# Attention row-max pass: the near-diagonal corner term moved from an accumulating matmul on TensorE into the VectorE reduction, with its constant tile, scratch tile and semaphores

A Trainium2 kernel in raw Bass, reviewed for correctness before it was run.

## The reference

~~~python
import numpy as np
import jax
import jax.numpy as jnp
def _softmax(x, axis=-1):
    return jax.nn.softmax(x, axis=axis)
def _gelu(x):
    return jax.nn.gelu(x, approximate=True)
def _silu(x):
    return jax.nn.silu(x)
def _sigmoid(x):
    return jax.nn.sigmoid(x)
def _layernorm(x, axis=-1, eps=1e-05):
    m = jnp.mean(x, axis=axis, keepdims=True)
    v = jnp.var(x, axis=axis, keepdims=True)
    return (x - m) / jnp.sqrt(v + eps)
def _scatter_add(tgt, idx, src, axis=0):
    return tgt.at[idx].add(src)
def _segment_sum(src, seg, n):
    return jax.ops.segment_sum(src, seg, n)
kernel_name = 'mk_seq_postln_d1_jaxref_r8_49c300'
def setup_inputs(seed: int=0):
    np.random.seed(seed)
    _w = jnp.asarray
    def _L0_attn_setup():
        import math
        import jax, jax.numpy as jnp
        import numpy as np
        D_MODEL = 128
        NUM_HEADS = 16
        HEAD_DIM = D_MODEL // NUM_HEADS
        B, T = (4, 256)
        def _get_slopes(n_heads: int) -> np.ndarray:
            def pow2_slopes(n):
                start = 2 ** (-2 ** (-(math.log2(n) - 3)))
                return [start * start ** i for i in range(n)]
            if math.log2(n_heads).is_integer():
                return np.array(pow2_slopes(n_heads), dtype=np.float32)
            closest = 2 ** math.floor(math.log2(n_heads))
            slopes = pow2_slopes(closest)
            slopes += pow2_slopes(2 * closest)[0::2][:n_heads - closest]
            return np.array(slopes[:n_heads], dtype=np.float32)
        key = jax.random.key(seed)
        ks = jax.random.split(key, 6)
        init = 0.02
        return {'x': jax.random.normal(ks[0], (B, T, D_MODEL), dtype=jnp.float32), 'wq': jax.random.normal(ks[1], (D_MODEL, D_MODEL), dtype=jnp.float32) * init, 'wk': jax.random.normal(ks[2], (D_MODEL, D_MODEL), dtype=jnp.float32) * init, 'wv': jax.random.normal(ks[3], (D_MODEL, D_MODEL), dtype=jnp.float32) * init, 'wo': jax.random.normal(ks[4], (D_MODEL, D_MODEL), dtype=jnp.float32) * init, 'bo': jnp.zeros((D_MODEL,), dtype=jnp.float32)}
    _L0_attn_in = _L0_attn_setup()
    def _L0_ffn_setup():
        import jax, jax.numpy as jnp
        import numpy as np
        D_IN, D_HID = (128, 512)
        def _ternary(key, shape):
            return jax.random.randint(key, shape, -1, 2).astype(jnp.float32)
        def _tlin(x, w, s):
            return jnp.einsum('bsi,oi->bso', x, w) * s
        key = jax.random.key(seed)
        ks = jax.random.split(key, 12)
        inv = lambda fan: 1.0 / np.sqrt(fan).astype(np.float32)
        return {'x': jax.random.normal(ks[0], (4, 256, D_IN), dtype=jnp.float32), 'w1_w': _ternary(ks[1], (D_HID, D_IN)), 'w1_s': jax.random.uniform(ks[2], (D_HID,), dtype=jnp.float32) * inv(D_IN), 'w2_w': _ternary(ks[3], (D_HID, D_IN)), 'w2_s': jax.random.uniform(ks[4], (D_HID,), dtype=jnp.float32) * inv(D_IN), 'h1_w': _ternary(ks[5], (D_HID, D_HID)), 'h1_s': jax.random.uniform(ks[6], (D_HID,), dtype=jnp.float32) * inv(D_HID), 'h2_w': _ternary(ks[7], (D_HID, D_HID)), 'h2_s': jax.random.uniform(ks[8], (D_HID,), dtype=jnp.float32) * inv(D_HID), 'w3_w': _ternary(ks[9], (D_IN, D_HID)), 'w3_s': jax.random.uniform(ks[10], (D_IN,), dtype=jnp.float32) * inv(D_HID)}
    _L0_ffn_in = _L0_ffn_setup()
    _d = {'L0_attn_x': _L0_attn_in['x'], 'L0_attn_wq': _L0_attn_in['wq'], 'L0_attn_wk': _L0_attn_in['wk'], 'L0_attn_wv': _L0_attn_in['wv'], 'L0_attn_wo': _L0_attn_in['wo'], 'L0_attn_bo': _L0_attn_in['bo'], 'L0_ffn_w1_w': _L0_ffn_in['w1_w'], 'L0_ffn_w1_s': _L0_ffn_in['w1_s'], 'L0_ffn_w2_w': _L0_ffn_in['w2_w'], 'L0_ffn_w2_s': _L0_ffn_in['w2_s'], 'L0_ffn_h1_w': _L0_ffn_in['h1_w'], 'L0_ffn_h1_s': _L0_ffn_in['h1_s'], 'L0_ffn_h2_w': _L0_ffn_in['h2_w'], 'L0_ffn_h2_s': _L0_ffn_in['h2_s'], 'L0_ffn_w3_w': _L0_ffn_in['w3_w'], 'L0_ffn_w3_s': _L0_ffn_in['w3_s']}
    _x0 = _d['L0_attn_x']
    _d['L0_attn_x'] = jax.random.normal(jax.random.fold_in(jax.random.key(seed), 1), (32, 256, 128), dtype=_x0.dtype)
    del _x0
    return _d
def reference(L0_attn_x, L0_attn_wq, L0_attn_wk, L0_attn_wv, L0_attn_wo, L0_attn_bo, L0_ffn_w1_w, L0_ffn_w1_s, L0_ffn_w2_w, L0_ffn_w2_s, L0_ffn_h1_w, L0_ffn_h1_s, L0_ffn_h2_w, L0_ffn_h2_s, L0_ffn_w3_w, L0_ffn_w3_s):
    def _L0_attn_ref(x, wq, wk, wv, wo, bo):
        import math
        import jax, jax.numpy as jnp
        import numpy as np
        D_MODEL = 128
        NUM_HEADS = 16
        HEAD_DIM = D_MODEL // NUM_HEADS
        B, T = (4, 256)
        def _get_slopes(n_heads: int) -> np.ndarray:
            def pow2_slopes(n):
                start = 2 ** (-2 ** (-(math.log2(n) - 3)))
                return [start * start ** i for i in range(n)]
            if math.log2(n_heads).is_integer():
                return np.array(pow2_slopes(n_heads), dtype=np.float32)
            closest = 2 ** math.floor(math.log2(n_heads))
            slopes = pow2_slopes(closest)
            slopes += pow2_slopes(2 * closest)[0::2][:n_heads - closest]
            return np.array(slopes[:n_heads], dtype=np.float32)
        Bx, Tx, _ = x.shape
        H, Dh = (NUM_HEADS, HEAD_DIM)
        scale = math.sqrt(Dh)
        q = (x @ wq.T).reshape(Bx, Tx, H, Dh).transpose(0, 2, 1, 3)
        k = (x @ wk.T).reshape(Bx, Tx, H, Dh).transpose(0, 2, 1, 3)
        v = (x @ wv.T).reshape(Bx, Tx, H, Dh).transpose(0, 2, 1, 3)
        attn = jnp.einsum('bhqd,bhkd->bhqk', q, k) / scale
        pos = jnp.arange(Tx)
        dist = -jnp.abs(pos[None, :] - pos[:, None]).astype(jnp.float32)
        slopes = jnp.asarray(_get_slopes(H))
        attn = attn + slopes[None, :, None, None] * dist[None, None, :, :]
        attn = jax.nn.softmax(attn, axis=-1)
        out = jnp.einsum('bhqk,bhkd->bhqd', attn, v)
        out = out.transpose(0, 2, 1, 3).reshape(Bx, Tx, H * Dh)
        return out @ wo.T + bo
    def _L0_ffn_ref(x, w1_w, w1_s, w2_w, w2_s, h1_w, h1_s, h2_w, h2_s, w3_w, w3_s):
        import jax, jax.numpy as jnp
        import numpy as np
        D_IN, D_HID = (128, 512)
        def _ternary(key, shape):
            return jax.random.randint(key, shape, -1, 2).astype(jnp.float32)
        def _tlin(x, w, s):
            return jnp.einsum('bsi,oi->bso', x, w) * s
        h = jax.nn.silu(_tlin(x, w1_w, w1_s)) * _tlin(x, w2_w, w2_s)
        h = jax.nn.gelu(_tlin(h, h1_w, h1_s), approximate=False)
        h = jax.nn.gelu(_tlin(h, h2_w, h2_s), approximate=False)
        return _tlin(h, w3_w, w3_s)
    x = L0_attn_x
    x = _layernorm(x + _L0_attn_ref(x, L0_attn_wq, L0_attn_wk, L0_attn_wv, L0_attn_wo, L0_attn_bo), axis=-1)
    x = _layernorm(x + _L0_ffn_ref(x, L0_ffn_w1_w, L0_ffn_w1_s, L0_ffn_w2_w, L0_ffn_w2_s, L0_ffn_h1_w, L0_ffn_h1_s, L0_ffn_h2_w, L0_ffn_h2_s, L0_ffn_w3_w, L0_ffn_w3_s), axis=-1)
    return x
_drawn_inputs = setup_inputs
def setup_inputs(seed=0):
    import zlib
    import numpy as np
    out = dict(_drawn_inputs(seed))
    spreads = {'L0_attn_bo': (0.0, 0.1)}
    factors = {'L0_attn_wq': 8.0,
     'L0_attn_wk': 8.0,
     'L0_attn_wv': 5.463,
     'L0_attn_wo': 5.554,
     'L0_ffn_w1_w': 8.0,
     'L0_ffn_w1_s': 8.0,
     'L0_ffn_w2_w': 8.0,
     'L0_ffn_w2_s': 8.0,
     'L0_ffn_h1_w': 8.0,
     'L0_ffn_h1_s': 8.0,
     'L0_ffn_h2_w': 8.0,
     'L0_ffn_h2_s': 8.0,
     'L0_ffn_w3_w': 8.0,
     'L0_ffn_w3_s': 8.0}
    for name, (base, spread) in spreads.items():
        noise = np.random.default_rng([zlib.crc32(name.encode()), seed]).standard_normal(out[name].shape)
        drawn = base * np.exp(spread * noise) if base else spread * noise
        out[name] = jnp.asarray(drawn.astype(out[name].dtype))
    for name, factor in factors.items():
        out[name] = (out[name] * factor).astype(out[name].dtype)
    return out
~~~

## The kernel before

This version passed the check below.

Parts that the change does not touch are left out, as marked.

~~~python
from contextlib import ExitStack
import numpy as np
import concourse.bass as bass
from concourse import mybir
F32 = mybir.dt.float32
F32R = mybir.dt.float32r
BF16 = mybir.dt.bfloat16
ACT = mybir.ActivationFunctionType
ALU = mybir.AluOpType
AX_X = mybir.AxisListType.X
AX_XY = mybir.AxisListType.XY
P = 128
BATCH = 32
SEQ = 256
D = 128
HEADS = 16
DH = D // HEADS
BLK = SEQ // P
HALF = HEADS // 2
GROUP = 4
VCOLS = 32
HID = 512
KT = HID // P
CHUNK = 512
CB = CHUNK // P
CHUNKS = BATCH * SEQ // CHUNK
EPS = 1e-5
N_PIECES = 8
DMA = 16
STACK = 3 * DH
MROW = P - 2
KA = MROW
STEPS_T = (MROW - STACK - 4) // BLK
CORNER = P - STEPS_T
QH, QL, KH, KL = range(4)
# ... lines 36 to 47 left out
A_BANK = [1 if h == 3 else (h - 4) % HEADS % 3 for h in range(HEADS)]
def a_released(b, h):
    before = [g for g in range(h - HEADS, h) if A_BANK[g % HEADS] == A_BANK[h]][-1]
    return b * HEADS + before + 1
def live(index, count):
    return not isinstance(index, int) or 0 <= index < count
def drive(eng, step, first, loop_from, loop_to, last, unroll):
    for t in range(first, loop_from):
        step(t, t % 2)
    with eng.Fori(0, (loop_to - loop_from) // unroll, 1) as i:
        for u in range(unroll):
            step(i * unroll + (loop_from + u), (loop_from + u) % 2)
    for t in range(loop_to, last + 1):
        step(t, t % 2)
def attention(nc, wts, x, xT, wqT, wkT, wvT, woT, bo, qscale, ident, corner, rows, x1_dram, qk_dram, raw_w, lo_max):
    slope = slopes()
    with ExitStack() as ctx:
        def sb(name, shape, dt=F32):
            return ctx.enter_context(nc.sbuf_tensor(name, shape, dt))
        def sem(name):
            return ctx.enter_context(nc.semaphore(name))
        wq_sb, wk_sb, wv_sb, wo_sb = (sb(n, [P, D]) for n in ("wq_sb", "wk_sb", "wv_sb", "wo_sb"))
        bo_sb = sb("bo_sb", [P, D])
        qscale_sb = sb("qscale_sb", [P, 1])
        id_sb = sb("id_sb", [P, P])
        idb_sb = sb("idb_sb", [P, P], BF16)
        corner_f = sb("corner_f", [P, CORNER])
        corner_sb = sb("corner_sb", [P, BLK, CORNER], BF16)
        rows_sb = sb("rows_sb", [P, 2, SEQ])
        minus_half = sb("minus_half", [P, BLK])
        qk_stack = [sb(f"qk_stack{i}", [P, 2, HEADS, SEQ], F32R) for i in range(2)]
        q_stack, k_stack = ([tile[:, n, :, :] for tile in qk_stack] for n in range(2))
        probs = sb("probs", [P, HALF, BLK * SEQ])
        v_aug = [sb(f"v_aug{i}", [P, BLK, HEADS, VCOLS]) for i in range(2)]
        xT_sb = [sb(f"xT_sb{i}", [P, SEQ]) for i in range(2)]
        qk_sb = sb("qk_sb", [P, 4, SEQ], F32R)
        x_sb = [sb(f"x_sb{i}", [P, BLK, D]) for i in range(2)]
        xb_sb = [sb(f"xb_sb{i}", [P, BLK, D]) for i in range(2)]
        negmax = sb("negmax", [P, 2, HALF, BLK])
        mrow_hi = [sb(f"mrow_hi{i}", [BLK * HALF, P], F32R) for i in range(2)]
        mrow_lo = [sb(f"mrow_lo{i}", [BLK * HALF, P], F32R) for i in range(2)]
        o_sb = sb("o_sb", [P, HEADS // GROUP, SEQ])
        recip = sb("recip", [P, BLK, HEADS])
        o_norm = sb("o_norm", [P, BLK, D])
        oT_sb = sb("oT_sb", [P, SEQ])
        res = [sb(f"res{i}", [P, BLK, D]) for i in range(2)]
        bn6 = sb("bn6", [P, BLK, 6])
        meanvar = [sb(f"meanvar{i}", [P, BLK, 2]) for i in range(2)]
        vareps = sb("vareps", [P, BLK])
        rstd = sb("rstd", [P, BLK])
        x1_sb = [sb(f"x1_sb{i}", [P, BLK, D]) for i in range(2)]
        raw = sb("raw", [P, 2, 2, HID])
        ps_a = [ctx.enter_context(nc.psum_tensor(f"ps_a{i}", [P, 512], F32)) for i in range(3)]
        ps_b = [ctx.enter_context(nc.psum_tensor(f"ps_b{i}", [P, 512], F32)) for i in range(2)]
        ps_o = ctx.enter_context(nc.psum_tensor("ps_o", [P, 2, SEQ], F32))
        ps_m = [ctx.enter_context(nc.psum_tensor(f"ps_m{i}", [P, 512], F32)) for i in range(2)]
        passed = {e: sem(f"passed_{e}") for e in ("sp", "dve", "pool")}
        qk_const_landed = sem("qk_const_landed")
        const_landed = sem("const_landed")
        const_set = sem("const_set")
        rows_landed = sem("rows_landed")
        rows_laid = sem("rows_laid")
        v_laid = sem("v_laid")
        xT_landed, x_landed = sem("xT_landed"), sem("x_landed")
        qk_done, qk_hi, qk_lo = sem("qk_done"), sem("qk_hi"), sem("qk_lo")
        spilled = sem("spilled")
        stacked = [sem(f"stacked{i}") for i in range(2)]
        v_done, v_copied = sem("v_done"), sem("v_copied")
        scores_a, max_done = sem("scores_a"), sem("max_done")
        mT_done, m_hi, m_lo = sem("mT_done"), sem("m_hi"), sem("m_lo")
        m_landed = [sem(f"m_landed{i}") for i in range(2)]
        scores_b, exp_done = sem("scores_b"), sem("exp_done")
        pv_done, o_copied = sem("pv_done"), sem("o_copied")
        o_turned, recip_done, normed = sem("o_turned"), sem("recip_done"), sem("normed")
        oT_done, oT_copied = sem("oT_done"), sem("oT_copied")
        wo_done, res_done = sem("wo_done"), sem("res_done")
        bn_done, stats_done = sem("bn_done"), sem("stats_done")
        eps_done, rstd_done = sem("eps_done"), sem("rstd_done")
        xb_done, x1_done, x1_stored = sem("xb_done"), sem("x1_done"), sem("x1_stored")
        raw_landed, raw_split = [sem(f"raw_landed{i}") for i in range(2)], sem("raw_split")
        raw_hi, lo_seen = sem("raw_hi"), sem("lo_seen")
        pieces = []
        for (hi, lo), src in zip(wts, raw_w):
            kt = hi.shape[1]
            for a in range(0, kt, 2):
                pieces.append((hi[:, a:min(a + 2, kt), :], lo[:, a:min(a + 2, kt), :],
                               src[:, a:min(a + 2, kt), :]))
        piece_step = [-2, -2, -1, -1, 0, 0, 1, 1]
        assert len(pieces) == N_PIECES == len(piece_step)
        def raw_piece(n):
            return raw[:, n % 2, 0:pieces[n][2].shape[1], 0:pieces[n][2].shape[2]]
        N_CONST, N_QK_CONST = 5, 3
        STEPS = dict(first=-2, loop_from=3, loop_to=BATCH - 3, last=BATCH, unroll=2)
        FIRST = STEPS["first"]
        block = ctx.enter_context(nc.Block())
        @block.sync
        def _(sp):
            sp.dma_start(xT_sb[0][:], xT[0]).then_inc(xT_landed, DMA)
            sp.dma_start(rows_sb[:], rows).then_inc(rows_landed, DMA)
            for dst, src in ((wq_sb, wqT), (wk_sb, wkT), (qscale_sb, qscale)):
                sp.dma_start(dst[:], src).then_inc(qk_const_landed, DMA)
            for dst, src in ((id_sb, ident), (corner_f, corner), (wv_sb, wvT), (wo_sb, woT), (bo_sb, bo)):
                sp.dma_start(dst[:], src).then_inc(const_landed, DMA)
            sp.wait_ge(xT_landed, DMA)
            sp.dma_start(xT_sb[1][:], xT[1]).then_inc(xT_landed, DMA)
            sp.dma_start(x_sb[0][:], x[0].rearrange("(a p) d -> p a d", p=P)).then_inc(x_landed, DMA)
            def stack(b, par, hf):
                heads = slice(hf * HALF, (hf + 1) * HALF)
                sp.dma_start(qk_stack[par][0:STACK, :, heads, :].bitcast(F32),
                             qk_dram[par, :, :, :, heads, :].rearrange("n r d h t -> (r d) n h t")).then_inc(stacked[hf], DMA)
            def spill(par):
                src = qk_sb[:].bitcast(F32)
                flat = qk_dram[par].rearrange("n r d h t -> (d h) (n r) t")
                sp.dma_start(flat[:, 1:5, :], src).then_inc(spilled, DMA)
                sp.dma_start(flat[:, 0:6:5, :], src[:, QH:KL:KH, :]).then_inc(spilled, DMA)
            def max_rows(b, par, hf):
                wait_apart(sp, m_lo, b * 2 + hf + 1, passed["sp"])
                for r, src in enumerate((mrow_hi[hf], mrow_lo[hf])):
                    dst = q_stack[par][MROW + r:MROW + r + 1, hf * HALF:(hf + 1) * HALF, :]
                    sp.dma_start(dst.bitcast(F32).rearrange("p h (b q) -> p (h b) q", b=BLK),
                                 src[:].bitcast(F32)).then_inc(m_landed[hf], DMA)
            def step(t, s):
# ... lines 170 to 183 left out
                if live(t + 2, BATCH):
                    wait_apart(sp, qk_lo, (t + 2) * 2 + 2, passed["sp"])
                    if live(t, BATCH):
                        wait_apart(sp, stacked[0], (t + 1) * DMA, passed["sp"])
                        wait_apart(sp, stacked[1], (t + 1) * DMA, passed["sp"])
                    spill(s)
                    wait_apart(sp, spilled, (t + 3) * 2 * DMA, passed["sp"])
                    if live(t, BATCH):
                        wait_apart(sp, scores_b, t * HEADS + HALF, passed["sp"])
                    if isinstance(t, int) and t < 0:
                        sp.wait_ge(rows_laid, 2 * (t + 3))
                    stack(t + 2, s, 0)
                if live(t + 1, BATCH):
                    max_rows(t + 1, 1 - s, 0)
                if live(t + 1, BATCH) and live(t, BATCH):
                    wait_apart(sp, xb_done, t, passed["sp"])
                    wait_apart(sp, x_landed, (t + 1) * DMA, passed["sp"])
                    sp.dma_start(x_sb[1 - s][:], x[t + 1].rearrange("(a p) d -> p a d", p=P)).then_inc(x_landed, DMA)
            drive(sp, step, **STEPS)
            sp.wait_ge(x1_done, BATCH)
            sp.wait_ge(x1_stored, (BATCH - 1) * DMA)
            sp.dma_start(x1_dram[BATCH - 1], x1_sb[(BATCH - 1) % 2][:]).then_inc(x1_stored, DMA)
            sp.wait_ge(x1_stored, BATCH * DMA)
        @block.tensor
        def _(pe):
            def add_corner(ps):
                out = ps[:].rearrange("p (b c) -> p b c", c=P)[:, 0:4:3, STEPS_T:P]
                return pe.matmul(out, idb_sb[:], corner_sb[:], start=False, stop=True, skip_group_check=True)
            def score_max(b, par, h):
                if h % HALF == 0:
                    wait(pe, stacked[h // HALF], (b + 1) * DMA)
                wait(pe, max_done, a_released(b, h))
                ps = ps_a[A_BANK[h]]
                for qb in range(BLK):
                    pe.matmul(ps[:, qb * SEQ:(qb + 1) * SEQ], q_stack[par][0:KA, h, qb * P:(qb + 1) * P],
                              k_stack[par][0:KA, h, :], start=(qb == 0), stop=False, skip_group_check=True)
            def score_exp(b, par, h):
                if h % HALF == 0:
                    wait(pe, m_landed[h // HALF], (b + 1) * 2 * DMA)
                wait(pe, exp_done, b * HEADS + h - 1)
                ps = ps_b[h % 2]
                for kb in range(BLK):
                    pe.matmul(ps[:, kb * SEQ:(kb + 1) * SEQ], k_stack[par][:, h, kb * P:(kb + 1) * P],
                              q_stack[par][:, h, :], start=(kb == 0), stop=False, skip_group_check=True)
            def pv(b, par, j):
                if j == 0:
                    wait(pe, v_copied, b + 1)
                wait(pe, exp_done, b * HEADS + GROUP * (j + 1))
                if j % 2 == 0:
                    wait(pe, o_copied, b * 2 + j // 2)
                for kb in range(BLK):
                    for g in range(GROUP):
                        h = j * GROUP + g
                        mm = pe.matmul(ps_o[VCOLS * g:VCOLS * (g + 1), j % 2, :],
                                       v_aug[par][:, kb, h, :], probs[:, h % HALF, kb * SEQ:(kb + 1) * SEQ],
                                       start=(kb == 0), stop=(kb == BLK - 1), skip_group_check=True)
                mm.then_inc(pv_done, 1)
            def turn_max(b, hf):
                wait(pe, max_done, b * HEADS + (hf + 1) * HALF)
                pe.transpose(ps_m[0][0:BLK * HALF, 0:P], negmax[:, hf, :, :].rearrange("p h a -> p (h a)"),
                             id_sb[:]).then_inc(mT_done, 1)
            def turn_o(b, qb):
                wait(pe, o_copied, b * 2 + 2)
                for j in range(HEADS // GROUP):
                    mm = pe.transpose(ps_m[qb][:, j * P:(j + 1) * P], o_sb[:, j, qb * P:(qb + 1) * P], id_sb[:])
                mm.then_inc(o_turned, 1)
            def step(t, s):
                if isinstance(t, int) and t == FIRST + 1:
                    pe.wait_ge(const_landed, N_CONST * DMA)
                    pe.wait_ge(const_set, 2)
                for k in range(HEADS):
                    if live(t + 1, BATCH):
                        score_max(t + 1, 1 - s, k)
                    if live(t, BATCH):
                        score_exp(t, s, k)
                    if live(t + 1, BATCH):
                        add_corner(ps_a[A_BANK[k]]).then_inc(scores_a, 1)
                    if live(t, BATCH):
                        add_corner(ps_b[k % 2]).then_inc(scores_b, 1)
                        if k >= 5 and k % GROUP == 1:
                            pv(t, s, k // GROUP - 1)
                    if k == 1 and live(t - 1, BATCH):
                        pv(t - 1, 1 - s, 3)
                    if k == 1 and live(t, BATCH):
                        wait(pe, m_lo, t * 2 + 1)
                        turn_max(t, 1)
                    if k == 2 and live(t + 1, BATCH):
                        wait(pe, xT_landed, (t + 2) * DMA)
                        if live(t - 2, BATCH):
                            wait(pe, res_done, t - 1)
                        elif live(t, BATCH):
                            wait(pe, v_copied, t + 1)
                        for tb in range(BLK):
                            mm = pe.matmul(ps_m[1][:, tb * D:(tb + 1) * D], xT_sb[1 - s][:, tb * P:(tb + 1) * P], wv_sb[:],
                                           start=True, stop=True)
                        mm.then_inc(v_done, 1)
                    if k == 3 and live(t + 2, BATCH):
                        wait(pe, xT_landed, (t + 3) * DMA)
                        if live(t, BATCH):
                            wait(pe, m_lo, t * 2 + 2)
                        else:
                            wait(pe, qk_lo, (t + 1) * 2 + 2)
                        if isinstance(t, int) and t == FIRST:
                            pe.wait_ge(qk_const_landed, N_QK_CONST * DMA)
                        for n, w in enumerate((wq_sb, wk_sb)):
                            mm = pe.matmul(ps_m[0][:, n * SEQ:(n + 1) * SEQ], w[:], xT_sb[s][:], start=True, stop=True)
                        mm.then_inc(qk_done, 1)
                    if k == 6 and live(t - 1, BATCH):
                        if live(t + 2, BATCH):
                            wait(pe, qk_lo, (t + 2) * 2 + 2)
                        elif live(t, BATCH):
# ... lines 295 to 304 left out
                    if k == 10 and live(t - 1, BATCH):
                        wait(pe, normed, (t - 1) * 2 + 2)
                        for qb in range(BLK):
                            mm = pe.transpose(ps_m[1][:, qb * P:(qb + 1) * P], o_norm[:, qb, :], id_sb[:])
                        mm.then_inc(oT_done, 1)
                    if k == 9 and live(t + 1, BATCH):
                        if live(t - 1, BATCH):
# ... lines 312 to 315 left out
                    if k == 12 and live(t - 1, BATCH):
                        wait(pe, oT_copied, t)
                        for qb in range(BLK):
                            mm = pe.matmul(ps_m[1][:, qb * D:(qb + 1) * D], oT_sb[:, qb * P:(qb + 1) * P], wo_sb[:],
                                           start=True, stop=True)
                        mm.then_inc(wo_done, 1)
            drive(pe, step, **STEPS)
        @block.scalar
        def _(act):
            def max_hi(b, hf):
                wait(act, mT_done, b * 2 + hf + 1)
                wait(act, m_landed[hf], b * 2 * DMA)
                nc.scalar.activation(mrow_hi[hf][:], ps_m[0][0:BLK * HALF, 0:P], ACT.Copy).then_inc(m_hi, 1)
            def copy_o(b, hf):
                wait(act, pv_done, b * 4 + hf * 2 + 2)
                wait(act, o_turned, b * 2)
                nc.scalar.activation(o_sb[:, 2 * hf:2 * hf + 2, :], ps_o[:], ACT.Copy).then_inc(o_copied, 1)
            def step(t, s):
                for k in range(HEADS):
                    if live(t, BATCH):
                        wait(act, scores_b, t * HEADS + k + 1)
                        if k % GROUP == 0:
                            wait(act, pv_done, t * 4 + k // GROUP - 1)
                        nc.scalar.activation(probs[:, k % HALF, :], ps_b[k % 2][:], ACT.Exp,
                                             scale=slope[k]).then_inc(exp_done, 1)
                    if k == 1 and live(t, BATCH):
# ... lines 342 to 353 left out
                        wait(act, qk_done, t + 3)
                        wait(act, spilled, (t + 2) * 2 * DMA)
                        nc.scalar.activation(qk_sb[:, QH, :], ps_m[0][:, 0:SEQ], ACT.Copy,
                                             scale=qscale_sb[:, 0:1]).then_inc(qk_hi, 1)
                        nc.scalar.activation(qk_sb[:, KH, :], ps_m[0][:, SEQ:2 * SEQ], ACT.Copy).then_inc(qk_hi, 1)
                    if k == 10 and live(t + 1, BATCH):
                        max_hi(t + 1, 0)
                    if k == 10 and live(t - 1, BATCH):
                        wait(act, oT_done, t)
                        wait(act, wo_done, t - 1)
                        nc.scalar.activation(oT_sb[:], ps_m[1][:, 0:SEQ], ACT.Copy).then_inc(oT_copied, 1)
                    if k == 10 and live(t, BATCH):
                        copy_o(t, 0)
                if isinstance(t, int):
                    for n, at in enumerate(piece_step):
                        if at == t:
                            act.wait_ge(raw_landed[n % 2], (n // 2 + 1) * DMA)
                            nc.scalar.activation(pieces[n][0], raw_piece(n), ACT.Copy).then_inc(raw_hi, 1)
                    if t == FIRST:
                        nc.scalar.activation(qk_stack[1][:, 1, :, :],
                                             rows_sb[:, 1, :].unsqueeze(1).broadcast_to([P, HEADS, SEQ]),
                                             ACT.Copy).then_inc(rows_laid, 1)
            act.wait_ge(rows_landed, DMA)
            nc.scalar.activation(qk_stack[0][:, 1, :, :], rows_sb[:, 1, :].unsqueeze(1).broadcast_to([P, HEADS, SEQ]),
                                 ACT.Copy).then_inc(rows_laid, 1)
            act.wait_ge(qk_const_landed, N_QK_CONST * DMA)
            drive(act, step, **STEPS)
        @block.vector
        def _(dve):
            dve.wait_ge(rows_landed, DMA)
            nc.vector.tensor_copy(qk_stack[0][:, 0, :, :], rows_sb[:, 0, :].unsqueeze(1).broadcast_to([P, HEADS, SEQ])
                                  ).then_inc(rows_laid, 1)
            dve.wait_ge(const_landed, N_CONST * DMA)
            nc.vector.tensor_copy(idb_sb[:], id_sb[:]).then_inc(const_set, 1)
            nc.vector.tensor_copy(corner_sb[:], corner_f[:].unsqueeze(1).broadcast_to([P, BLK, CORNER])).then_inc(const_set, 1)
            def max_lo(b, hf):
                wait(dve, m_hi, b * 2 + hf + 1)
                nc.vector.tensor_tensor(mrow_lo[hf][:], ps_m[0][0:BLK * HALF, 0:P], mrow_hi[hf][:].bitcast(F32),
                                        ALU.subtract).then_inc(m_lo, 1)
            def normalise(b, qb):
                quad = ps_m[qb][:].rearrange("p (h c) -> p h c", c=VCOLS)
                wait(dve, o_turned, b * 2 + qb + 1)
                nc.vector.reciprocal(recip[:, qb, :], quad[:, :, DH]).then_inc(recip_done, 1)
                wait(dve, oT_done, b)
                wait(dve, recip_done, b * 2 + qb + 1)
                nc.vector.tensor_tensor(o_norm[:, qb, :].rearrange("p (h d) -> p h d", d=DH), quad[:, :, 0:DH],
                                        recip[:, qb, :].unsqueeze(2).broadcast_to([P, HEADS, DH]),
                                        ALU.mult).then_inc(normed, 1)
            def step(t, s):
                for k in range(HEADS):
                    if live(t + 1, BATCH):
                        wait(dve, scores_a, (t + 1) * HEADS + k + 1)
                        if k % HALF == 0:
                            wait(dve, mT_done, (t + 1) * 2 + k // HALF - 1)
                        nc.vector.tensor_reduce(negmax[:, k // HALF, k % HALF, :],
                                                ps_a[A_BANK[k]][:].rearrange("p (b c) -> p b c", b=BLK), AX_X, ALU.max,
                                                negate=True).then_inc(max_done, 1)
                    if k == 2 and live(t, BATCH):
                        max_lo(t, 1)
                    if k == 5 and live(t + 2, BATCH):
                        wait(dve, qk_hi, (t + 3) * 2)
                        nc.vector.scalar_tensor_tensor(
                            out=qk_sb[:, QL, :], in0=ps_m[0][:, 0:SEQ], scalar=qscale_sb[:, 0:1],
                            in1=qk_sb[:, QH, :].bitcast(F32), op0=ALU.mult, op1=ALU.subtract).then_inc(qk_lo, 1)
                        nc.vector.tensor_tensor(qk_sb[:, KL, :], ps_m[0][:, SEQ:2 * SEQ], qk_sb[:, KH, :].bitcast(F32),
                                                ALU.subtract).then_inc(qk_lo, 1)
                    if k in (7, 8) and live(t - 1, BATCH):
                        normalise(t - 1, k - 7)
                    if k == 10 and live(t + 1, BATCH):
                        max_lo(t + 1, 0)
                    if k == 13 and live(t - 1, BATCH):
                        wait(dve, wo_done, t)
                        wait(dve, xb_done, t)
                        wait(dve, x1_done, t - 2)
                        r = res[1 - s]
                        nc.vector.tensor_tensor(r[:].rearrange("p a d -> p (a d)"), ps_m[1][:, 0:BLK * D],
                                                xb_sb[1 - s][:].rearrange("p a d -> p (a d)"), ALU.add).then_inc(res_done, 1)
                        wait(dve, res_done, t)
                        for a in range(BLK):
                            nc.vector.bn_stats(bn6[:, a, :], res[1 - s][:, a, :]).then_inc(bn_done, 1)
                    if k == 14 and live(t - 1, BATCH):
                        wait_apart(dve, bn_done, t * BLK, passed["dve"])
                        for a in range(BLK):
                            nc.vector.bn_aggr(meanvar[1 - s][:, a, :], bn6[:, a, :]).then_inc(stats_done, 1)
                if isinstance(t, int):
                    for n, at in enumerate(piece_step):
                        if at == t:
                            hi, lo, _ = pieces[n]
                            dve.wait_ge(raw_hi, n + 1)
                            nc.vector.tensor_tensor(lo, raw_piece(n), hi.bitcast(F32), ALU.subtract).then_inc(raw_split, 1)
                            dve.wait_ge(raw_split, n + 1)
                            nc.vector.tensor_reduce(lo_max[:, n:n + 1], lo.bitcast(F32), AX_XY, ALU.max,
                                                    apply_absolute_value=True).then_inc(lo_seen, 1)
                    if t == FIRST:
                        nc.vector.tensor_copy(qk_stack[1][:, 0, :, :],
                                              rows_sb[:, 0, :].unsqueeze(1).broadcast_to([P, HEADS, SEQ])
                                              ).then_inc(rows_laid, 1)
            drive(dve, step, **STEPS)
        @block.gpsimd
        def _(pool):
# ... lines 454 to 458 left out
            def step(t, s):
                if live(t, BATCH):
# ... lines 461 to 463 left out
                    wait(pool, res_done, t - 1)
                    nc.gpsimd.tensor_tensor(xb_sb[s][:], x_sb[s][:], bo_b, ALU.add).then_inc(xb_done, 1)
                if live(t - 1, BATCH):
                    mv = meanvar[1 - s]
                    wait_apart(pool, stats_done, t * BLK, passed["pool"])
                    nc.gpsimd.tensor_scalar(vareps[:], mv[:, :, 1], EPS, None, ALU.add).then_inc(eps_done, 1)
                    wait(pool, eps_done, t + 1)
                    nc.gpsimd.tensor_tensor(rstd[:], vareps[:], minus_half[:], ALU.pow).then_inc(rstd_done, 1)
                    wait(pool, rstd_done, t)
                    wait_apart(pool, x1_stored, (t - 2) * DMA, passed["pool"])
                    for a in range(BLK):
                        ins = nc.gpsimd.tensor_scalar(x1_sb[1 - s][:, a, :], res[1 - s][:, a, :], mv[:, a, 0:1],
                                                      rstd[:, a:a + 1], ALU.subtract, ALU.mult)
                    ins.then_inc(x1_done, 1)
                if isinstance(t, int):
                    for n, at in enumerate(piece_step):
# ... lines 480 to 484 left out
def ffn(nc, wts, scales, ident, x1_dram, out, lo_max):
    (w1h, w1l), (w2h, w2l), (h1h, h1l), (h2h, h2l), (w3h, w3l) = wts
    with ExitStack() as ctx:
        def sb(name, shape, dt=F32):
            return ctx.enter_context(nc.sbuf_tensor(name, shape, dt))
        def sem(name):
            return ctx.enter_context(nc.semaphore(name))
# ... lines 492 to 514 left out
        ps_r = [ctx.enter_context(nc.psum_tensor(f"ps_r{i}", [P, 512], F32)) for i in range(4)]
        ps_s = [ctx.enter_context(nc.psum_tensor(f"ps_s{i}", [P, 512], F32)) for i in range(2)]
        ps_y = ctx.enter_context(nc.psum_tensor("ps_y", [P, 512], F32))
        ps_x = ctx.enter_context(nc.psum_tensor("ps_x", [P, 512], F32))
# ... lines 519 to 530 left out
        STEPS = dict(first=-2, loop_from=3, loop_to=CHUNKS - 3, last=CHUNKS, unroll=1)
        FIRST = STEPS["first"]
# ... lines 533 to 537 left out
        NB = CHUNK // SEQ
# ... lines 539 to 565 left out
        def _(pe):
            def product(ps, o, wh, wl, ah, al, kt, ready=None):
                for k in range(kt):
                    if ready is not None:
                        ready(k)
                    w_hi = wh[:, k, o * P:(o + 1) * P]
                    a_hi, a_lo = (ah[:, k, :], al[:, k, :]) if kt > 1 else (ah[:], al[:])
                    pe.matmul(ps[:], w_hi, a_hi, start=(k == 0), stop=False)
                    if wl is not None:
                        pe.matmul(ps[:], wl[:, k, o * P:(o + 1) * P], a_hi, start=False, stop=False)
                    mm = pe.matmul(ps[:], w_hi, a_lo, start=False, stop=(k == kt - 1))
                return mm
            def step(c, s, lows):
                if live(c, CHUNKS):
# ... lines 580 to 595 left out
                if live(c + 2, CHUNKS):
# ... lines 597 to 600 left out
                    for a in range(CB):
                        mm = pe.transpose(ps_x[:, a * P:(a + 1) * P], x_in[:, a, :], id_sb[:])
                    mm.then_inc(xT_done, 1)
                if live(c - 1, CHUNKS):
                    wait(pe, y_copied, c)
                    for a in range(CB):
                        mm = pe.transpose(ps_y[:, a * P:(a + 1) * P], y_sb[:, a * P:(a + 1) * P], id_sb[:])
                    mm.then_inc(y_turned, 1)
                if live(c, CHUNKS):
                    for o in range(KT):
# ... lines 611 to 617 left out
            pe.wait_ge(lo_marked, 1)
            pe.matmul(ps_y[:, 0:N_PIECES], ones[:], has_lo[:], start=True, stop=True).then_inc(lo_counted, 1)
            pe.wait_ge(flag_set, 1)
            any_lo = pe.value_load(flag[:].bitcast(mybir.dt.int32))
# ... lines 622 to 627 left out
        def _(act):
# ... lines 629 to 659 left out
            drive(act, step, **STEPS)
        @block.vector
        def _(dve):
            def lows(c, hi, lo, done, signal):
                for o in range(KT):
                    wait(dve, done, c * KT + o + 1)
                    nc.vector.tensor_tensor(lo[:, o, :], gelu_f[:, o % 2, :], hi[:, o, :].bitcast(F32),
                                            ALU.subtract).then_inc(signal, 1)
            def step(c, s):
                if live(c, CHUNKS):
                    lows(c, g2h, g2l, gelu2_done, g2_lo)
                if live(c + 1, CHUNKS):
                    wait(dve, l2_done, (c + 1) * KT)
                    for o in range(KT):
                        n = (c + 1) * KT + o + 1
                        wait(dve, silu_done, n)
                        wait(dve, up_in, n)
                        nc.vector.scalar_tensor_tensor(out=gate_f[:, o % 2, :], in0=ps_r[o][:], scalar=sc[:, 1, o:o + 1],
                                                       in1=act_f[:, o % 2, :], op0=ALU.mult,
                                                       op1=ALU.mult).then_inc(gate_done, 1)
                        wait(dve, gate_done, n)
                        nc.vector.tensor_copy(g1h[:, o, :], gate_f[:, o % 2, :]).then_inc(g1_hi, 1)
                        wait(dve, g1_hi, n)
                        nc.vector.tensor_tensor(g1l[:, o, :], gate_f[:, o % 2, :], g1h[:, o, :].bitcast(F32),
                                                ALU.subtract).then_inc(g1_lo, 1)
                if live(c + 2, CHUNKS):
                    wait(dve, x_hi, c + 3)
                    nc.vector.tensor_tensor(xl[:], ps_x[:], xh[:].bitcast(F32), ALU.subtract).then_inc(x_lo, 1)
                if live(c - 1, CHUNKS):
                    wait(dve, y_turned, c)
                    wait(dve, xres_landed, c * NB * DMA)
                    wait(dve, out_done, c - 1)
                    nc.vector.tensor_tensor(res[:].rearrange("p a d -> p (a d)"), ps_y[:],
                                            x_res[:].rearrange("p a d -> p (a d)"), ALU.add).then_inc(res_done, 1)
                    wait(dve, res_done, c)
                    for a in range(CB):
                        nc.vector.bn_stats(bn6[:, a, :], res[:, a, :]).then_inc(bn_done, 1)
                    wait_apart(dve, bn_done, c * CB, passed["dve"])
                    for a in range(CB):
                        nc.vector.bn_aggr(meanvar[:, a, :], bn6[:, a, :]).then_inc(stats_done, 1)
                if live(c, CHUNKS):
                    lows(c, g3h, g3l, gelu3_done, g3_lo)
            nc.vector.tensor_scalar(has_lo[:], lo_max[:], 0.0, None, ALU.not_equal).then_inc(lo_marked, 1)
            dve.wait_ge(lo_counted, 1)
            nc.vector.tensor_reduce(flag[:], ps_y[0:1, 0:N_PIECES], AX_X, ALU.max).then_inc(flag_set, 1)
            drive(dve, step, **STEPS)
        @block.gpsimd
        def _(pool):
            nc.gpsimd.memset(ones[:], 1.0).then_inc(ones_set, 1)
            nc.gpsimd.memset(minus_half[:], -0.5).then_inc(eps_done, 1)
            def step(c, s):
                if live(c - 1, CHUNKS):
                    wait_apart(pool, stats_done, c * CB, passed["pool"])
                    nc.gpsimd.tensor_scalar(vareps[:], meanvar[:, :, 1], EPS, None, ALU.add).then_inc(eps_done, 1)
                    wait(pool, eps_done, c + 1)
                    nc.gpsimd.tensor_tensor(rstd[:], vareps[:], minus_half[:], ALU.pow).then_inc(rstd_done, 1)
                    wait(pool, rstd_done, c)
                    wait_apart(pool, out_stored, (c - 1) * NB * DMA, passed["pool"])
                    for a in range(CB):
                        ins = nc.gpsimd.tensor_scalar(y_out[:, a, :], res[:, a, :], meanvar[:, a, 0:1],
                                                      rstd[:, a:a + 1], ALU.subtract, ALU.mult)
                    ins.then_inc(out_done, 1)
            drive(pool, step, **STEPS)
def build(nc, a, out):
    x1_dram = nc.dram_tensor("x1_scratch", [BATCH, P, BLK, D], F32, kind="Internal").ap()
    qk_dram = nc.dram_tensor("qk_scratch", [2, 2, 3, DH, HEADS, SEQ], F32, kind="Internal").ap()
    with ExitStack() as ctx:
        wts = []
        for name, kt, n in (("w1", 1, HID), ("w2", 1, HID), ("h1", KT, HID), ("h2", KT, HID), ("w3", KT, D)):
            wts.append(tuple(ctx.enter_context(nc.sbuf_tensor(f"{name}_{part}", [P, kt, n], F32R)) for part in ("hi", "lo")))
        lo_max = ctx.enter_context(nc.sbuf_tensor("lo_max", [P, N_PIECES], F32))
# ... lines 731 to 735 left out
def bias_rows():
# ... lines 737 to 743 left out
    for block in (first, second):
        for t in range(1, STEPS_T + 1):
            pairs.append((block * (local >= t), 2.0 * block * (local >= t)))
    rows = np.zeros((P, 2, SEQ), np.float32)
# ... lines 748 to 751 left out
def shape_constants():
    i = np.arange(CORNER, dtype=np.float32)
    corner = np.zeros((P, CORNER), np.float32)
    corner[STEPS_T:, :] = 2.0 * np.minimum(i[:, None], i[None, :])
    qscale = np.tile(1.0 / (np.array(slopes()) * np.sqrt(float(DH))), DH).astype(np.float32)
    return {
# ... lines 758 to 764 left out
def kernel(**inputs):
# ... lines 766 to 776 left out
    }
    nc = bacc.Bacc("TRN2", target_bir_lowering=False, num_devices=1)
    arrays, operands = {}, {}
    for name, value in laid.items():
        value = np.ascontiguousarray(value)
        arrays[f"in_{name}"] = value
        operands[name] = nc.dram_tensor(f"in_{name}", value.shape, mybir.dt.from_np(value.dtype), kind="ExternalInput").ap()
    out = nc.dram_tensor("out_0", (BATCH, SEQ, D), F32, kind="ExternalOutput").ap()
# ... lines 785 to 788 left out
~~~

## The change

The row-max pass needs max over k of (scores + corner), where the corner fills in the part of the distance bias that the stacked bias rows do not cover. TensorE used to add it with one identity matmul per head. The change lays the corner out once in SBUF as `corner_rows`, and VectorE adds it while reducing, with one `tensor_tensor_reduce` per query block that negates the sum and takes the minimum. TensorE loses 16 matmuls per sequence, and `scores_a` is signalled as soon as the score matmuls finish.

~~~diff
--- before.py
+++ after.py
@@ -82,8 +82,10 @@
         xT_sb = [sb(f"xT_sb{i}", [P, SEQ]) for i in range(2)]
         qk_sb = sb("qk_sb", [P, 4, SEQ], F32R)
         x_sb = [sb(f"x_sb{i}", [P, BLK, D]) for i in range(2)]
         xb_sb = [sb(f"xb_sb{i}", [P, BLK, D]) for i in range(2)]
+        corner_rows = sb("corner_rows", [P, BLK, SEQ])
+        scored = sb("scored", [P, SEQ])
         negmax = sb("negmax", [P, 2, HALF, BLK])
         mrow_hi = [sb(f"mrow_hi{i}", [BLK * HALF, P], F32R) for i in range(2)]
         mrow_lo = [sb(f"mrow_lo{i}", [BLK * HALF, P], F32R) for i in range(2)]
         o_sb = sb("o_sb", [P, HEADS // GROUP, SEQ])
@@ -110,8 +112,9 @@
         v_laid = sem("v_laid")
         xT_landed, x_landed = sem("xT_landed"), sem("x_landed")
         qk_done, qk_hi, qk_lo = sem("qk_done"), sem("qk_hi"), sem("qk_lo")
         spilled = sem("spilled")
+        corner_zero, corner_laid = sem("corner_zero"), sem("corner_laid")
         stacked = [sem(f"stacked{i}") for i in range(2)]
         v_done, v_copied = sem("v_done"), sem("v_copied")
         scores_a, max_done = sem("scores_a"), sem("max_done")
         mT_done, m_hi, m_lo = sem("mT_done"), sem("m_hi"), sem("m_lo")
@@ -214,10 +217,12 @@
                     wait(pe, stacked[h // HALF], (b + 1) * DMA)
                 wait(pe, max_done, a_released(b, h))
                 ps = ps_a[A_BANK[h]]
                 for qb in range(BLK):
-                    pe.matmul(ps[:, qb * SEQ:(qb + 1) * SEQ], q_stack[par][0:KA, h, qb * P:(qb + 1) * P],
-                              k_stack[par][0:KA, h, :], start=(qb == 0), stop=False, skip_group_check=True)
+                    mm = pe.matmul(ps[:, qb * SEQ:(qb + 1) * SEQ], q_stack[par][0:KA, h, qb * P:(qb + 1) * P],
+                              k_stack[par][0:KA, h, :], start=(qb == 0), stop=True,
+                              skip_group_check=True)
+                mm.then_inc(scores_a, 1)
             def score_exp(b, par, h):
                 if h % HALF == 0:
                     wait(pe, m_landed[h // HALF], (b + 1) * 2 * DMA)
                 wait(pe, exp_done, b * HEADS + h - 1)
@@ -255,10 +260,8 @@
                     if live(t + 1, BATCH):
                         score_max(t + 1, 1 - s, k)
                     if live(t, BATCH):
                         score_exp(t, s, k)
-                    if live(t + 1, BATCH):
-                        add_corner(ps_a[A_BANK[k]]).then_inc(scores_a, 1)
                     if live(t, BATCH):
                         add_corner(ps_b[k % 2]).then_inc(scores_b, 1)
                         if k >= 5 and k % GROUP == 1:
                             pv(t, s, k // GROUP - 1)
@@ -384,8 +387,13 @@
             nc.vector.tensor_copy(qk_stack[0][:, 0, :, :], rows_sb[:, 0, :].unsqueeze(1).broadcast_to([P, HEADS, SEQ])
                                   ).then_inc(rows_laid, 1)
             dve.wait_ge(const_landed, N_CONST * DMA)
             nc.vector.tensor_copy(idb_sb[:], id_sb[:]).then_inc(const_set, 1)
+            nc.vector.memset(corner_rows[:], 0.0).then_inc(corner_zero, 1)
+            dve.wait_ge(corner_zero, 1)
+            for qb in range(BLK):
+                nc.vector.tensor_copy(corner_rows[:, qb, qb * P + STEPS_T:(qb + 1) * P], corner_f[:]).then_inc(corner_laid, 1)
+            dve.wait_ge(corner_laid, 2)
             nc.vector.tensor_copy(corner_sb[:], corner_f[:].unsqueeze(1).broadcast_to([P, BLK, CORNER])).then_inc(const_set, 1)
             def max_lo(b, hf):
                 wait(dve, m_hi, b * 2 + hf + 1)
                 nc.vector.tensor_tensor(mrow_lo[hf][:], ps_m[0][0:BLK * HALF, 0:P], mrow_hi[hf][:].bitcast(F32),
@@ -404,11 +412,13 @@
                     if live(t + 1, BATCH):
                         wait(dve, scores_a, (t + 1) * HEADS + k + 1)
                         if k % HALF == 0:
                             wait(dve, mT_done, (t + 1) * 2 + k // HALF - 1)
-                        nc.vector.tensor_reduce(negmax[:, k // HALF, k % HALF, :],
-                                                ps_a[A_BANK[k]][:].rearrange("p (b c) -> p b c", b=BLK), AX_X, ALU.max,
-                                                negate=True).then_inc(max_done, 1)
+                        for qb in range(BLK):
+                            ins = nc.vector.tensor_tensor_reduce(
+                                scored[:], ps_a[A_BANK[k]][:, qb * SEQ:(qb + 1) * SEQ], corner_rows[:, qb, :], -1.0, 3e38,
+                                ALU.add, ALU.min, negmax[:, k // HALF, k % HALF, qb:qb + 1])
+                        ins.then_inc(max_done, 1)
                     if k == 2 and live(t, BATCH):
                         max_lo(t, 1)
                     if k == 5 and live(t + 2, BATCH):
                         wait(dve, qk_hi, (t + 3) * 2)
~~~

## The check

The check is the build for the chip, then a run in the instruction-level simulator with its race detector on. The run must end, and the outputs must be finite and agree with the reference within bounds. The ways it can end:

A. it passes
B. a data race: two accesses to the same memory (SBUF, PSUM or DRAM) that nothing orders, a PSUM bank conflict among them
C. a semaphore race: a wait that different increments can meet, or an increment or clear that is not ordered with a wait and can change what the wait sees
D. deadlock or hang: instructions wait on each other for ever, whether the build finds the cycle, the simulator stops, or the run times out
E. NaN or inf turns up in an output or on the way
F. wrong values: finite, but they differ from the reference by more than the check allows
G. a read of memory that was never written or still holds another tile's data, or an access out of bounds
H. the build refuses the kernel: no space, an operand or instruction that the hardware rules do not allow, or a check of the builder such as low-precision accumulation
I. the chip stops the program with an error

## The review, before the run

**Same-engine writes to `scored` (least trusted).** Both `qb` instructions of every head write all of `scored[:]`, 32 writes per batch. Nothing waits between `qb=0` and `qb=1`. The next head waits only on `scores_a` (heads 0 and 8 also on `mT_done`), which TensorE may have raised long before.
- Nothing reads `scored`, so no value depends on the order. The open question is whether the race detector accepts write-after-write on one in-order engine.
- The Trainium skill's VectorE page shows same-engine read-after-write to be unsafe. It says nothing of the kind about two writes.
- The passing kernel relies on in-order completion. `ins.then_inc(x1_done, 1)` sits only on the last of two Pool instructions, and accumulating matmuls rewrite one PSUM region without waits.
- Against that, every other visible VectorE rewrite has an intervening wait, and the new setup code waits on `corner_zero` between memset and copy. This suspicion does not close fully.

**ps_a banks.** TensorE writes and VectorE reads.
- `scores_a` is raised on the `qb=1` matmul, once per head as before, so `(t + 1) * HEADS + k + 1` still counts correctly.
- `max_done` is raised once per head, on the `qb=1` reduction. In-order completion makes it cover the `qb=0` read as well.
- `a_released` is unchanged. For h=0 the previous user of bank 0 is head 13, so the wait is b*16-2, which is 14 heads of batch b-1. That is correct.
- No bank is read and written at once.

**Written-bits.** `start=(qb == 0)` clears the bits of the whole bank. The `qb=1` matmul with `start=False` then overwrites columns 256–511, as it did before. `stop=True` is set on both, and group checks are skipped.

**Corner geometry.** STEPS_T = (126-24-4)//2 = 49 and CORNER = 79.
- The old matmul hit 128-column blocks 0 and 3 of the bank, columns 49–127 of each. That is qb=0 with k 49–127, and qb=1 with k 177–255.
- `corner_rows[:, qb, qb * P + STEPS_T:(qb + 1) * P]` names the same places.
- Corner values reach 2*78 = 156, exact in bf16, so the fp32 copy agrees with the old term and with the corner still added to `ps_b`.

**Setup order.** `corner_f` is among the five `const_landed` transfers that VectorE waits for. The memset is waited for through `corner_zero`. The two disjoint copies give 2 increments, met by `wait_ge(corner_laid, 2)` before any step reads the tile. `const_set` still reaches 2 for TensorE.

**negmax.** Each instruction writes a `[P, 1]` slot, and both query blocks are covered. `wait(dve, mT_done, ...)` still precedes the first overwrite of each half. `turn_max` waits for all eight heads of the half.

**Reduction semantics.** With scale -1.0, the minimum of -(s + corner) from 3e38 is -max, matching the old `negate=True`. 3e38 is finite in fp32. This relies on the positional order (out, in0, in1, scale, initial value, op0, op1, accumulator) and on the scale acting before the reduction. The choice of arguments fits that reading.

**Operand rules.** One input is in PSUM and one in SBUF, both fp32 and both starting at partition 0. That respects the limit of one PSUM tensor input. The remaining build risk is support for this instruction.

**Deadlock.** `scores_a` now rises earlier and no new cross-engine wait was added. TensorE's waits are unchanged, so no cycle appears.

**Stack reuse.** `stack` still waits on `scores_b`, which follows all matmuls of those heads. `score_max` reads rows 0–125 only, so `max_rows` writing rows 126–127 does not touch its operands.

**Space.** The change adds 3 KiB per partition to roughly 170 KiB, and two semaphores. Both fit.

Chances: A 52%, B 32%, C 1%, D 2%, E 1%, F 4%, G 1%, H 6%, I 1%.

Forecast: A

## The result

The version failed with a data race.

~~~text
RaceCondition: Single-core race (core 0)
WRITE(scored) without proper synchronization with prior op WRITE(scored) which is DVE instruction #14, but this WRITE is only synchronized with DVE instructions through #11.
Prior Instruction I-2674 : DVE TENSOR_TENSOR_REDUCE_ADD_MIN wait:S[scores_a]>=1 out=[dt.float32@scored_set:[[256, 128], [1, 256]], dt.float32@negmax_set:[[32, 128], [1, 1]]] in=[dt.float32@ps_a0_set:[[512, 128], [1, 256]], dt.float32@corner_rows_set:[[512, 128], [1, 256]], 300000000000000000000000000000000000000, -1] isa_opcode=174 verify=True op_name=TENSOR_TENSOR_REDUCE_ADD_MIN rd1_en=True subdim=0 shape=CustomDveShape.TTSS imm2=0.0 row=1 perf_max=0 stateful=False 
Current Instruction I-2675 : DVE TENSOR_TENSOR_REDUCE_ADD_MIN out=[dt.float32@scored_set:[[256, 128], [1, 256]], dt.float32@negmax_set+1:[[32, 128], [1, 1]]] in=[dt.float32@ps_a0_set+256:[[512, 128], [1, 256]], dt.float32@corner_rows_set+256:[[512, 128], [1, 256]], 300000000000000000000000000000000000000, -1] isa_opcode=174 verify=True op_name=TENSOR_TENSOR_REDUCE_ADD_MIN rd1_en=True subdim=0 shape=CustomDveShape.TTSS imm2=0.0 row=1 perf_max=0 stateful=False 
~~~

## The repair

A later version passed the same check. Against the failing version:

~~~diff
--- before.py
+++ after.py
@@ -78,19 +78,19 @@
         qk_stack = [sb(f"qk_stack{i}", [P, 2, HEADS, SEQ], F32R) for i in range(2)]
         q_stack, k_stack = ([tile[:, n, :, :] for tile in qk_stack] for n in range(2))
         probs = sb("probs", [P, HALF, BLK * SEQ])
         v_aug = [sb(f"v_aug{i}", [P, BLK, HEADS, VCOLS]) for i in range(2)]
         xT_sb = [sb(f"xT_sb{i}", [P, SEQ]) for i in range(2)]
         qk_sb = sb("qk_sb", [P, 4, SEQ], F32R)
         x_sb = [sb(f"x_sb{i}", [P, BLK, D]) for i in range(2)]
         xb_sb = [sb(f"xb_sb{i}", [P, BLK, D]) for i in range(2)]
         corner_rows = sb("corner_rows", [P, BLK, SEQ])
-        scored = sb("scored", [P, SEQ])
+        scored = sb("scored", [P, 2, BLK, SEQ])
         negmax = sb("negmax", [P, 2, HALF, BLK])
         mrow_hi = [sb(f"mrow_hi{i}", [BLK * HALF, P], F32R) for i in range(2)]
         mrow_lo = [sb(f"mrow_lo{i}", [BLK * HALF, P], F32R) for i in range(2)]
         o_sb = sb("o_sb", [P, HEADS // GROUP, SEQ])
         recip = sb("recip", [P, BLK, HEADS])
         o_norm = sb("o_norm", [P, BLK, D])
         oT_sb = sb("oT_sb", [P, SEQ])
         res = [sb(f"res{i}", [P, BLK, D]) for i in range(2)]
         bn6 = sb("bn6", [P, BLK, 6])
@@ -404,24 +404,25 @@
                 nc.vector.reciprocal(recip[:, qb, :], quad[:, :, DH]).then_inc(recip_done, 1)
                 wait(dve, oT_done, b)
                 wait(dve, recip_done, b * 2 + qb + 1)
                 nc.vector.tensor_tensor(o_norm[:, qb, :].rearrange("p (h d) -> p h d", d=DH), quad[:, :, 0:DH],
                                         recip[:, qb, :].unsqueeze(2).broadcast_to([P, HEADS, DH]),
                                         ALU.mult).then_inc(normed, 1)
             def step(t, s):
                 for k in range(HEADS):
                     if live(t + 1, BATCH):
-                        wait(dve, scores_a, (t + 1) * HEADS + k + 1)
                         if k % HALF == 0:
                             wait(dve, mT_done, (t + 1) * 2 + k // HALF - 1)
+                        wait(dve, max_done, (t + 1) * HEADS + k - 1)
+                        wait_apart(dve, scores_a, (t + 1) * HEADS + k + 1, passed["dve"])
                         for qb in range(BLK):
                             ins = nc.vector.tensor_tensor_reduce(
-                                scored[:], ps_a[A_BANK[k]][:, qb * SEQ:(qb + 1) * SEQ], corner_rows[:, qb, :], -1.0, 3e38,
+                                scored[:, k % 2, qb, :], ps_a[A_BANK[k]][:, qb * SEQ:(qb + 1) * SEQ], corner_rows[:, qb, :], -1.0, 3e38,
                                 ALU.add, ALU.min, negmax[:, k // HALF, k % HALF, qb:qb + 1])
                         ins.then_inc(max_done, 1)
                     if k == 2 and live(t, BATCH):
                         max_lo(t, 1)
                     if k == 5 and live(t + 2, BATCH):
                         wait(dve, qk_hi, (t + 3) * 2)
                         nc.vector.scalar_tensor_tensor(
                             out=qk_sb[:, QL, :], in0=ps_m[0][:, 0:SEQ], scalar=qscale_sb[:, 0:1],
                             in1=qk_sb[:, QH, :].bitcast(F32), op0=ALU.mult, op1=ALU.subtract).then_inc(qk_lo, 1)
~~~

## Which parts matter

Each of these was run through the same check:

- only the part of the repair at lines 87 to 87 (from `scored = sb("scored", [P, SEQ])`) of the failing version: was refused by the build ("AssertionError: custom_op TENSOR_TENSOR_REDUCE_ADD_MIN: free size mismatch: AP[0] has 256 elements per partition, AP[1] has 1024 elements per partition /   line 384, in attention: @block.vector /   line 461, in _: drive(dve, step, **STEPS)")
- only the part of the repair at lines 413 to 418 (from `wait(dve, scores_a, (t + 1) * HEADS + k + 1)`) of the failing version: was refused by the build ("IndexError: too many indices for AP: access pattern is 2-dimensional, but 4 were indexed /   line 384, in attention: @block.vector /   line 462, in _: drive(dve, step, **STEPS)")

## Why

**The fault.** The change gives VectorE one scratch tile, `scored = sb("scored", [P, SEQ])`. Each head then runs `for qb in range(BLK):` with `tensor_tensor_reduce(scored[:], ...)`. Both query blocks write the same 256 columns on all 128 partitions, and no wait stands between them. The old `tensor_reduce` wrote a distinct slot of `negmax` for each head of a batch, and the `mT_done` waits stand before those slots are reused in the next batch.

**How the message arises.** VectorE's instructions count out as follows:
- Setup gives six: the `qk_stack[0]` copy, `idb_sb`, the memset, two `corner_rows` copies and `corner_sb`.
- Step t=-2 gives seven more. #7 and #8 are the two `qk_lo` writers. #9 and #10 are the subtract and reduce of piece 0, and #11 and #12 those of piece 1. #13 is the `qk_stack[1]` copy.
- Step t=-1 begins head 0 of batch 0, so `qb=0` is #14 and `qb=1` is the next.

This fits the message. The prior instruction carries `wait:S[scores_a]>=1`, which is `(t + 1) * HEADS + k + 1` at t=-1, k=0. It reads `ps_a0`, the bank of head 0. The latest VectorE instruction whose completion VectorE has waited for is #11, through `dve.wait_ge(raw_split, n + 1)` with n=1. The `qb=1` instruction shows no wait at all, so its write is not ordered after #14's write of the same bytes.

Later heads have the same defect. In the lines shown, `scores_a` brings back the `max_done` that TensorE itself waited for, and `a_released` usually asks for the head three back.

**What the repair does.** Two pieces work together:
- `scored = sb("scored", [P, 2, BLK, SEQ])` with `scored[:, k % 2, qb, :]` gives each query block its own region. That removes the reported pair.
- `wait(dve, max_done, (t + 1) * HEADS + k - 1)` makes heads through k-2 complete before head k writes. Head k-2 is the previous user of the same parity slot. At k=0 the count is (t+1)*16-1, which covers head 14 of the preceding batch.

`max_done` is raised only on `qb=1`. The passing run shows the check lets it cover the earlier `qb=0` write too.

The slots alone would not be enough, by counting (not run). At head 2 of batch 0, TensorE's wait is `a_released(0, 2)` = 0, so `scores_a` says nothing about head 0, which shares the parity slot.

This orders the writes properly and does not hide them. The bytes are dead, though, so no result depends on that order.

**What the partial runs decide.** Each half was refused at build: the tile alone for a size mismatch (256 against 1024 elements), the loop lines alone for too many indices on a 2-D tile. They show that the tile shape and its indexing must change together. They do not separate the new slots from the new wait.

**What is unrelated.** The corner layout, the reduction's arguments apart from its output `scored`, `corner_zero`, `corner_laid` and the moved `scores_a` increment are unchanged in the version that passed. By the counting above (not run), the order on `scored` needs neither the move of `mT_done` ahead of `scores_a` nor the replacement of `wait` with `wait_apart`. Why `wait_apart` was used is not settled, since its body is left out above.

## On a chip

Probably no wrong values: the change introduces `scored`, and no line reads it, so either order of the two writes leaves `negmax` as it should be. This rests on the code; the Trainium skill's page "VectorE: DVE Perf Modes" measures stale same-engine reads after writes, and nothing shown measures two writes without a reader.

## The review in hindsight

The review named the cause exactly, placed it first as least trusted, and then chose A at 52% against 32% for B.

The step that went wrong is the use made of "The passing kernel relies on in-order completion." The statement holds, but its two examples do not carry over to a rewrite on VectorE. The Pool instructions before `ins.then_inc(x1_done, 1)` write disjoint slices `x1_sb[1 - s][:, a, :]`. They show that a later increment may vouch for an earlier instruction to someone who waits on it. They do not show that an engine may overwrite its own bytes with no wait. The accumulating matmuls are on TensorE, so they say nothing about how the check treats VectorE.

"Nothing reads `scored`, so no value depends on the order" is true, but the check objects to unordered accesses, whether or not a value depends on them.

The nearest precedent was in the change itself. The `corner_rows` memset followed by `tensor_copy` is a pure write over a write on VectorE, and the code puts `dve.wait_ge(corner_zero, 1)` between them. The review cited that line and noted that every other visible VectorE rewrite has a wait, but gave this less weight than the weaker analogies. The rest of its reasoning on corner geometry, argument order, counts and build support agrees with the version that passed.

## What to carry to other kernels

When a fused instruction brings in an output that nobody reads, treat that scratch tile as a real buffer. The race detector refused two unordered VectorE writes to it although nothing read it and both ran on one engine. Off TensorE, check that instructions issued without a wait or an explicit drain between them write separate regions, and that before a region is reused the engine reusing it has passed a wait or an explicit drain that covers its last writer. Here the increment of the next VectorE compute instruction stood in for the writer's own; the Trainium skill's page "PSUM — Partial Sum Buffer" warns that an increment on a trailing nop is not a completion signal, and DMAs from one issuing engine need not complete in order. An increment on the last instruction helps only where something waits for it before the reuse.
